# A change to a kernel

A Trainium2 kernel in raw Bass. Each change is traced through the code before it is run; then its result is given, and at the end why.

## The inputs

The reference program's inputs, by name, type and shape:

~~~text
x: float32 [8, 2048, 64]
adj: float32 [8, 2048, 2048]
nodemask: float32 [8, 2048]
L0_gnn_U: float32 [2048, 16]
L0_gnn_w_scale: float32 []
L1_gnn_W0: float32 [64, 128]
L1_gnn_b0: float32 [128]
L1_gnn_W1: float32 [128, 128]
L1_gnn_b1: float32 [128]
L1_gnn_W2: float32 [128, 128]
L1_gnn_b2: float32 [128]
L1_gnn_Wout: float32 [128, 64]
L1_gnn_bout: float32 [64]
L2_gnn_W_neighbors: float32 [64, 64]
L2_gnn_W_self: float32 [64, 64]
L2_gnn_bias: float32 [1, 64]
L3_gnn_kernel: float32 [64, 64]
~~~

## The kernel

This version passes the check below. Parts that the changes do not touch are left out, as marked.

~~~python
from contextlib import ExitStack
import numpy as np
import concourse.bass as bass
from concourse import mybir
def adjacency_stack_kernel(
    nc: bass.Bass,
    x: bass.AP,
    adj: bass.AP,
    nodemask: bass.AP,
    U: bass.AP,
    w_scale: bass.AP,
    W0: bass.AP,
    b0: bass.AP,
    W1: bass.AP,
    b1: bass.AP,
    W2: bass.AP,
    b2: bass.AP,
    Wout: bass.AP,
    bout: bass.AP,
    W_neighbors: bass.AP,
    W_self: bass.AP,
    bias: bass.AP,
    W_l3: bass.AP,
    out: bass.AP,
):
    fp32 = mybir.dt.float32
    bf16 = mybir.dt.bfloat16
    ALU = mybir.AluOpType
    ACT = mybir.ActivationFunctionType
    X = mybir.AxisListType.X
    B, N, C = x.shape
    HID = W1.shape[0]
    R = U.shape[1]
    P = 128
    T = N // P
    G = 4
    NG = T // G
    GN = G * P
    SLOTS = 4
    T_LOADS = T // SLOTS
    K_LOADS = (T - SLOTS) // SLOTS
    LOADS = T_LOADS + K_LOADS
    DMA = 16
    POOL_COLS = [704] + [1216] * (T - 1)
    DEG_EPS = 1e-12
    LN_EPS = 1e-5
    HALF = N // 2
    assert P == 2 * C and HID == P and T == 16 and NG == 4
    with ExitStack() as ctx:
        def sb(name, shape, dt=fp32):
            return ctx.enter_context(nc.sbuf_tensor(name, shape, dt))
        def sem(name):
            return ctx.enter_context(nc.semaphore(name))
        adjT = sb("adjT", [P, T, N])
        rows = sb("rows", [P, SLOTS, N])
        work = sb("work", [P, 3, N])
        ustat = sb("ustat", [P, N], bf16)
        umov = sb("umov", [P, N], bf16)
        xa = sb("xa", [P, T, C])
        xb = sb("xb", [P, T, C])
        w0s = sb("w0s", [P, HID])
        w1 = sb("w1", [P, HID])
        w2 = sb("w2", [P, HID])
# ... lines 64 to 69 left out
        b1b = sb("b1b", [P, HID])
        b2b = sb("b2b", [P, HID])
        boutb = sb("boutb", [P, C])
        biasb = sb("biasb", [P, C])
        wsc = sb("wsc", [P, 1])
        mask = sb("mask", [P, B, T])
# ... lines 76 to 78 left out
        colsum = sb("colsum", [P, T])
# ... lines 80 to 87 left out
        moments = sb("moments", [P, G, 2])
        var = sb("var", [P, G])
        rstd = sb("rstd", [P, G])
        xs = sb("xs", [P, 2, C])
        hT = work[:, 0, :]
        ys = work[:, 0, T * C:2 * T * C].rearrange("p (t c) -> p t c", c=C)
        msg = work[:, 1, :].rearrange("p (t d) -> p t d", d=HID)
        xT = work[:, 1, 0:T * C].rearrange("p (u n) -> p u n", n=P)
        agg = work[:, 2, 0:2 * GN].rearrange("p (s n) -> p s n", n=GN)
        yv = [work[:, 2, 1024 + i * 256:1280 + i * 256].rearrange("p (t c) -> p t c", c=C) for i in range(2)]
        x1m = xb
        x2b = work[:, 0, 0:T * C].rearrange("p (t c) -> p t c", c=C)
        diag = xb[:, :, :].rearrange("p (s t) c -> p s (t c)", s=2)
        adjT_flat = adjT[:, :, :].rearrange("p j i -> p (j i)")
        u_nat = adjT[:, 0, 0:T * R].rearrange("p (t r) -> p t r", r=R)
        u_rest = adjT[:, 1, 0:T * R].rearrange("p (t r) -> p t r", r=R)
        ustat_nat = adjT[:, 2, 0:HALF].bitcast(bf16).rearrange("p (t s r) -> p t s r", s=8, r=R)
        umov_nat = adjT[:, 3, 0:HALF].bitcast(bf16).rearrange("p (t s r) -> p t s r", s=8, r=R)
        ident_b = adjT[:, 4, 0:P // 2].bitcast(bf16)
        ps = ctx.enter_context(nc.psum_tensor("ps", [P, 8, 512], fp32))
# ... lines 108 to 119 left out
        half_summed = sem("half_summed")
        logits_done = sem("logits_done")
        sigmoid_done = sem("sigmoid_done")
        pool_added = sem("pool_added")
        dve_added = sem("dve_added")
# ... lines 125 to 129 left out
        acc_done = sem("acc_done")
        agg_ready = sem("agg_ready")
        hidden_done = sem("hidden_done")
        h_ready = sem("h_ready")
        diag_ready = sem("diag_ready")
        msg_done = sem("msg_done")
        msg_ready = sem("msg_ready")
        post_done = sem("post_done")
        post_read = sem("post_read")
        xT_done = sem("xT_done")
        xT_ready = sem("xT_ready")
        rowsum_ready = sem("rowsum_ready")
        dinv_ready = sem("dinv_ready")
        dinv_set = sem("dinv_set")
        bout_masked = sem("bout_masked")
        x1m_ready = sem("x1m_ready")
# ... lines 146 to 150 left out
        x_ready = sem("x_ready")
# ... lines 152 to 154 left out
        X_L0, X_L1, X_L2, X_L3, X_ALL = 0, NG, 2 * NG, 3 * NG, 4 * NG
        ACC_A, ACC_B, ACC_C, ACC_L2, ACC_L3, ACC_ALL = [i * NG for i in range(6)]
        AGG_L1, AGG_L2, AGG_L3, AGG_ALL = 2, 2 + NG, 2 + 2 * NG, 2 + 3 * NG
        all_rows = adj.rearrange("b n m -> (b n) m")
        def rows_of(b, J):
            at = b * N + J * P
            return all_rows[at:at + P, :] if isinstance(b, int) else all_rows[bass.ds(at, P), :]
        def nodes_of(a, b):
            v = a[b, :, :] if isinstance(b, int) else a[bass.ds(b, 1), :, :].rearrange("a n c -> (a n) c")
            return v.rearrange("(t p) c -> p t c", p=P)
        def T_loaded(b, I):
            return DMA * (b * LOADS + (I // SLOTS + 1))
        def K_loaded(b, J):
            if J >= T - SLOTS:
                return T_loaded(b, J)
            return DMA * (b * LOADS + (T_LOADS + (T - SLOTS - 1 - J) // SLOTS + 1))
        block = ctx.enter_context(nc.Block())
        @block.sync
        def _(sp):
            sp.dma_start(u_nat, U.rearrange("(t p) r -> p t r", p=P)).then_inc(u_loaded, DMA)
            def load_T(b, I):
                if I >= SLOTS:
                    sp.wait_ge(row_flipped, b * 2 * T + 2 * (I - SLOTS + 1))
                    sp.wait_ge(row_summed, b * 2 * T + 2 * (I - SLOTS + 1))
                sp.dma_start(rows[:, I % SLOTS, :], rows_of(b, I)).then_inc(row_loaded[I % SLOTS], DMA)
            def load_K(b, J, src):
                sp.wait_ge(pool_added, b * T + (T - SLOTS - J))
                sp.wait_ge(dve_added, b * T + (T - SLOTS - J))
                sp.wait_ge(half_summed, b * T + (T - SLOTS - J))
                sp.dma_start(rows[:, J % SLOTS, :], src).then_inc(row_loaded[J % SLOTS], DMA)
            def store(b, g):
                sp.wait_ge(x_ready, b * X_ALL + (X_L3 + g + 1))
                sp.dma_start(nodes_of(out, b)[:, g * G:(g + 1) * G, :],
                             xb[:, g * G:(g + 1) * G, :]).then_inc(stored, DMA)
# ... lines 189 to 196 left out
            for dst, src in ((w1, W1), (w2, W2), (wout, Wout)):
                sp.dma_start(dst[:, :], src).then_inc(const_loaded, DMA)
            for dst, src in ((b0b, b0), (b1b, b1), (b2b, b2), (boutb, bout)):
                sp.dma_start(dst[:, :], src.partition_broadcast(P)).then_inc(const_loaded, DMA)
            sp.dma_start(biasb[:, :], bias[0, :].partition_broadcast(P)).then_inc(const_loaded, DMA)
            sp.dma_start(wsc[:, :], w_scale.partition_broadcast(P)).then_inc(const_loaded, DMA)
            sp.dma_start(mask[:, :, :], nodemask).then_inc(const_loaded, DMA)
            for g in range(NG):
                sp.dma_start(xa[:, g * G:(g + 1) * G, :],
                             nodes_of(x, 0)[:, g * G:(g + 1) * G, :]).then_inc(x_loaded, DMA)
            for I in range(SLOTS, T):
                load_T(0, I)
            def batch(b, last, after=B):
                for J in range(T - SLOTS - 1, -1, -1):
                    at = after * N - (N - J * P)
                    load_K(b, J, all_rows[at:at + P, :] if last else all_rows[bass.ds(at, P), :])
                if not last:
                    sp.wait_ge(pool_added, b * T + T)
                    sp.wait_ge(dve_added, b * T + T)
                    sp.wait_ge(half_summed, b * T + T)
                    for I in (1, 2, 3, 0):
                        load_T(b + 1, I)
                    sp.wait_ge(x_ready, b * X_ALL + X_L3)
                    for g in (1, 2, 3, 0):
                        sp.dma_start(xa[:, g * G:(g + 1) * G, :],
                                     nodes_of(x, b + 1)[:, g * G:(g + 1) * G, :]).then_inc(x_loaded, DMA)
                for g in range(NG - 1):
                    if not last:
                        for I in range((g + 1) * G, (g + 2) * G):
                            load_T(b + 1, I)
                    store(b, g)
                store(b, NG - 1)
                sp.wait_ge(stored, (b + 1) * NG * DMA)
                sp.sem_inc(stores_over, 1)
            with sp.Fori(1, B) as after:
# ... lines 232 to 234 left out
        def _(pe):
# ... lines 236 to 245 left out
            def flip_row(b, I):
                pe.wait_ge(row_loaded[I % SLOTS], T_loaded(b, I))
                for h in range(2):
                    if I >= 1:
                        pe.wait_ge(adjT_ready, b * 2 * T + (2 * (I - 1) + h + 1))
                    for j in range(T // 2):
                        last = pe.transpose(ps[:, 4 + 2 * h + j // G, (j % G) * P:(j % G + 1) * P],
                                            rows[:, I % SLOTS, (h * T // 2 + j) * P:(h * T // 2 + j + 1) * P],
                                            ident[:, :])
                    last.then_inc(row_flipped, 1)
            def narrow(bank, g, feats, k):
                for o in range(2):
                    last = pe.matmul(ps[o * C:(o + 1) * C, bank, :], feats[:, k + o, :],
                                     adjT[:, k + o, g * GN:(g + 1) * GN], start=(k == 0), stop=(k + 2 == T))
                return last
            def wide(bank, g, k):
                return pe.matmul(ps[:, bank, :], msg[:, k, :], adjT[:, k, g * GN:(g + 1) * GN],
                                 start=(k == 0), stop=(k + 1 == T))
            def narrow_product(feats, g, bank):
                for k in range(0, T, 2):
                    last = narrow(bank, g, feats, k)
                last.then_inc(acc_done, 1)
            def post(ready, value, lhs, rhs, bank, at=0):
                pe.wait_ge(ready, value)
                for c in range(G):
                    last = pe.matmul(ps[:, bank, at + c * C:at + (c + 1) * C], lhs(c), rhs, start=True, stop=True)
                return last
            def batch(b, is_last):
                def product(i, half):
                    pe.wait_ge(xs_ready, b * T + (i + 1))
                    for o in range(2):
                        g = 2 * half + o
                        last = pe.matmul(ps[o * C:(o + 1) * C, half, :], xs[:, i % 2, :],
                                         work[:, i % 3, g * GN:(g + 1) * GN],
                                         start=(i == 0), stop=(i + 1 == T))
                    if half == 1:
                        last.then_inc(k_used, 1)
                pe.wait_ge(adjT_ready, b * 2 * T + 2 * T)
                for i in range(T):
                    J = T - 1 - i
# ... lines 286 to 303 left out
                def first_two(ready, base, feats, tail):
                    for q in range(NG):
                        pe.wait_ge(ready, base + (q + 1))
                        for g in range(2):
                            for k in range(q * G, (q + 1) * G, 2):
                                last = narrow(g, g, feats, k)
                            if q == NG - 1:
                                last.then_inc(acc_done, 1)
                        if q == 0:
                            tail()
                def hidden(g):
                    pe.wait_ge(agg_ready, b * AGG_ALL + (AGG_L1 + g + 1))
                    pe.wait_ge(diag_ready, b * NG + (g + 1))
                    if g >= 2:
                        pe.wait_ge(h_ready, b * 3 * NG + (g - 1))
                    pe.matmul(ps[:, 4 + g % 2, :], w0s[:, :], agg[:, g % 2, :], start=True, stop=False)
                    pe.matmul(ps[:, 4 + g % 2, :], b0b[:, :], diag[:, g % 2, :],
                              start=False, stop=True).then_inc(hidden_done, 1)
                def message(layer, g, w):
                    pe.wait_ge(h_ready, b * 3 * NG + (layer * NG + g + 1))
                    if g >= 2:
                        pe.wait_ge(msg_ready, b * 2 * NG + (layer * NG + g - 1))
                    for c in range(G):
                        t = g * G + c
                        last = pe.matmul(ps[:, 6 + g % 2, c * HID:(c + 1) * HID], hT[:, t * P:(t + 1) * P], w[:, :],
                                         start=True, stop=True)
                    last.then_inc(msg_done, 1)
                first_two(x_ready, b * X_ALL + X_L0, xa, lambda: None)
                narrow_product(xa, 2, 2)
                hidden(0)
                hidden(1)
                narrow_product(xa, 3, 3)
                hidden(2)
                message(0, 0, w1)
                message(0, 1, w1)
                hidden(3)
                message(0, 2, w1)
                message(0, 3, w1)
                for layer in range(2):
                    for q in range(NG):
                        pe.wait_ge(msg_ready, b * 2 * NG + (layer * NG + q + 1))
                        for g in range(2):
                            for k in range(q * G, (q + 1) * G):
                                last = wide(g, g, k)
                            if q == NG - 1:
                                last.then_inc(acc_done, 1)
                    for g in range(2, NG):
                        for k in range(T):
                            last = wide(g, g, k)
                        last.then_inc(acc_done, 1)
                        if layer == 1 and g == 2:
                            for gg in range(2):
                                out_layer(pe, b, gg)
                    if layer == 0:
                        for g in range(NG):
                            message(1, g, w2)
                out_layer(pe, b, 2)
                first_two(x_ready, b * X_ALL + X_L1, xa, lambda: out_layer(pe, b, 3))
                for v in range(2):
                    for u in range(v * G, (v + 1) * G):
                        last = pe.transpose(ps[:, 6 + v, (u % G) * P:(u % G + 1) * P],
                                            xa[:, 2 * u:2 * u + 2, :].rearrange("p t c -> p (t c)"), ident[:, :])
                    last.then_inc(xT_done, 1)
                def post_L2(g):
                    if g >= 2:
                        pe.wait_ge(post_read, b * X_ALL + (X_L2 + g - 1))
                    pe.wait_ge(xT_ready, b * 2 + (g // 2 + 1))
                    for v in range(G // 2):
                        pe.matmul(ps[:, 4 + g % 2, (G + 2 * v) * C:(G + 2 * v + 2) * C],
                                  xT[:, g * G // 2 + v, :], wss[:, :], start=True, stop=True)
                    post(agg_ready, b * AGG_ALL + (AGG_L2 + g + 1), lambda c: agg[:, g % 2, c * P:(c + 1) * P],
                         wns[:, :], 4 + g % 2).then_inc(post_done, 1)
# ... lines 376 to 383 left out
                def post_L3(g):
                    if g >= 1:
                        pe.wait_ge(post_read, b * X_ALL + (X_L3 + g))
                    post(agg_ready, b * AGG_ALL + (AGG_L3 + g + 1), lambda c: agg[:, g % 2, c * P:(c + 1) * P],
                         wks[:, :], 3).then_inc(post_done, 1)
# ... lines 389 to 407 left out
            def out_layer(pe, b, g):
                if g >= 2:
                    pe.wait_ge(post_read, b * X_ALL + (X_L1 + g - 1))
                post(h_ready, b * 3 * NG + (2 * NG + g + 1), lambda c: hT[:, (g * G + c) * P:(g * G + c + 1) * P],
                     wout[:, :], 4 + g % 2).then_inc(post_done, 1)
# ... lines 413 to 419 left out
        def _(act):
# ... lines 421 to 425 left out
            def keep_row(b, I):
                for h in range(2):
                    act.wait_ge(row_flipped, b * 2 * T + (2 * I + h + 1))
                    act.activation(adjT[:, h * T // 2:(h + 1) * T // 2, I * P:(I + 1) * P],
                                   ps[:, 4 + 2 * h:6 + 2 * h, :].rearrange("p a (j n) -> p (a j) n", n=P),
                                   ACT.Copy).then_inc(adjT_ready, 1)
            def batch(b, is_last):
                def scale_features(i):
                    J = T - 1 - i
                    act.wait_ge(d_ready, b * T + (i + 1))
                    if i == 0:
                        act.wait_ge(x_loaded, (b + 1) * (NG * DMA))
                    if i >= 2:
                        act.wait_ge(k_used, b * T + (i - 1))
                    act.activation(xs[:, i % 2, :], xa[:, J, :], ACT.Copy, scale=dl0[:, J:J + 1]).then_inc(xs_ready, 1)
                for i in range(T):
# ... lines 442 to 447 left out
                    J = T - 1 - i
                    act.wait_ge(row_loaded[J % SLOTS], K_loaded(b, J))
                    if i == 0:
                        act.wait_ge(dve_added, b * T + 1)
                    act.activation(ps[:, 2:4, :].rearrange("p a n -> p (a n)"), rows[:, J % SLOTS, HALF:N], ACT.Copy,
                                   accum_out=rowpart[:, 1, J:J + 1]).then_inc(half_summed, 1)
                    act.wait_ge(half_summed, b * T + (i + 1))
                scale_features(T - 1)
                act.wait_ge(k_used, b * T + T)
                for half in range(2):
                    act.activation(agg[:, half, :], ps[:, half, :], ACT.Copy).then_inc(agg_ready, 1)
                def keep_agg(acc, g, bank):
                    act.wait_ge(acc_done, b * ACC_ALL + (acc + g + 1))
                    act.activation(agg[:, g % 2, :], ps[:, bank, :], ACT.Copy).then_inc(agg_ready, 1)
                def relu(src, g):
                    act.activation(hT[:, g * GN:(g + 1) * GN], ps[:, src, :], ACT.Relu).then_inc(h_ready, 1)
                keep_agg(ACC_A, 0, 0)
                keep_agg(ACC_A, 1, 1)
                for g in range(2):
                    act.wait_ge(hidden_done, b * NG + (g + 1))
                    relu(4 + g, g)
                keep_agg(ACC_A, 2, 2)
                keep_agg(ACC_A, 3, 3)
                for g in range(2, NG):
                    act.wait_ge(hidden_done, b * NG + (g + 1))
                    relu(4 + g % 2, g)
                for acc in (ACC_B, ACC_C):
                    for g in range(NG):
                        act.wait_ge(acc_done, b * ACC_ALL + (acc + g + 1))
                        relu(g, g)
                keep_agg(ACC_L2, 0, 0)
                keep_agg(ACC_L2, 1, 1)
                for v in range(2):
                    act.wait_ge(xT_done, b * 2 + (v + 1))
                    act.activation(xT[:, v * G:(v + 1) * G, :], ps[:, 6 + v, :].rearrange("p (u n) -> p u n", n=P),
                                   ACT.Copy).then_inc(xT_ready, 1)
                for g in range(2, NG):
                    act.wait_ge(post_done, b * X_ALL + (X_L2 + g - 1))
                    keep_agg(ACC_L2, g, g)
                for g in range(NG):
                    if g >= 2:
                        act.wait_ge(post_done, b * X_ALL + (X_L3 + g - 1))
                    keep_agg(ACC_L3, g, g % 3)
                    if not is_last:
# ... lines 492 to 499 left out
        def _(dve):
            steps = [0]
            def link(instruction):
                steps[0] += 1
                instruction.then_inc(dve_step, 1)
                dve.wait_ge(dve_step, steps[0])
            def restart():
                dve.sem_clear(dve_step)
                steps[0] = 0
# ... lines 509 to 521 left out
            restart()
            def sum_row(b, I):
                dve.wait_ge(row_loaded[I % SLOTS], T_loaded(b, I))
                dve.reduce_sum(rowpart[:, 0, I:I + 1], rows[:, I % SLOTS, 0:HALF], X).then_inc(row_summed, 2)
            def over(stat):
                return stat.unsqueeze(2).to_broadcast([P, G, C])
            def layer_norm(b, base, g, dst):
                y = yv[g % 2]
                for c in range(G):
                    last = dve.bn_stats(stats[:, c, :], y[:, c, :])
                link(last)
                for c in range(G):
                    last = dve.bn_aggr(moments[:, c, :], stats[:, c, :])
                link(last)
                dve.tensor_scalar(var[:, :], moments[:, :, 1], LN_EPS, None, ALU.add).then_inc(var_ready, 1)
                dve.wait_ge(rstd_ready, b * X_ALL + (base + g + 1))
                for c in range(G):
                    last = dve.tensor_scalar(dst[:, g * G + c, :], y[:, c, :], moments[:, c, 0:1], rstd[:, c:c + 1],
                                             ALU.subtract, ALU.mult)
                last.then_inc(x_ready, 1)
                dve.wait_ge(x_ready, b * X_ALL + (base + g + 1))
            def batch(b, is_last):
                def add_row(i):
                    J = T - 1 - i
                    if i == 0:
                        dve.wait_ge(adjT_ready, b * 2 * T + 2 * T)
                    if i >= 3:
                        dve.wait_ge(k_used, b * T + (i - 2))
                    dve.wait_ge(row_loaded[J % SLOTS], K_loaded(b, J))
                    cut = POOL_COLS[i]
                    dve.tensor_add(work[:, i % 3, cut:N], rows[:, J % SLOTS, cut:N],
                                   adjT[:, J, cut:N]).then_inc(dve_added, 1)
                add_row(0)
                for i in range(T):
                    J = T - 1 - i
# ... lines 557 to 574 left out
                def result(base, g, bank):
                    dve.wait_ge(post_done, b * X_ALL + (base + g + 1))
                    return ps[:, bank, 0:G * C].rearrange("p (t c) -> p t c", c=C)
                def seen(base, g):
                    dve.wait_ge(post_read, b * X_ALL + (base + g + 1))
                def grp(a, g):
                    return a[:, g * G:(g + 1) * G]
# ... lines 582 to 588 left out
                def diag_of(g):
                    if g >= 2:
                        dve.wait_ge(hidden_done, b * NG + (g - 1))
                    dve.tensor_mul(diag[:, g % 2, :].rearrange("p (t n) -> p t n", n=P),
                                   ident[:, :].unsqueeze(1).to_broadcast([P, G, P]),
                                   grp(rowsum, g).unsqueeze(2).to_broadcast([P, G, P])).then_inc(diag_ready, 1)
                def sum_columns(lo, hi):
                    for j in range(lo, hi):
                        last = dve.reduce_sum(colsum[:, j:j + 1], adjT[:, j, :], X)
                    return last
                def keep_message(layer, g, biases):
                    dve.wait_ge(msg_done, b * 2 * NG + (layer * NG + g + 1))
                    dve.tensor_add(msg[:, g * G:(g + 1) * G, :], ps[:, 6 + g % 2, :].rearrange("p (t d) -> p t d", d=HID),
                                   biases[:, :].unsqueeze(1).to_broadcast([P, G, HID])).then_inc(msg_ready, 1)
                diag_of(0)
                diag_of(1)
                sum_columns(0, 5)
                diag_of(2)
                diag_of(3)
                for g in range(NG):
                    keep_message(0, g, b1b)
                sum_columns(5, T - 1)
                link(sum_columns(T - 1, T))
                zero, safe, keep = tiny[:, 0, :], tiny[:, 1, :], tiny[:, 2, :]
                link(dve.tensor_scalar(zero, colsum[:, :], 0.0, None, ALU.is_equal))
                link(dve.tensor_add(safe, colsum[:, :], zero))
                link(dve.reciprocal(safe, safe))
                link(dve.tensor_scalar(keep, zero, -1.0, 1.0, ALU.mult, ALU.add))
                link(dve.tensor_mul(invdeg[:, :], safe, keep))
                link(dve.tensor_scalar(safe, rowsum[:, :], 1.0, None, ALU.add))
                link(dve.tensor_scalar(keep, safe, 0.0, None, ALU.is_gt))
                dve.tensor_scalar(safe, safe, 1e-37, None, ALU.max).then_inc(rowsum_ready, 1)
                dve.wait_ge(dinv_ready, b + 1)
                dve.tensor_mul(dinv[:, :], dinv[:, :], keep).then_inc(dinv_set, 1)
                dve.wait_ge(dinv_set, b + 1)
                dve.wait_ge(acc_done, b * ACC_ALL + (ACC_B + NG))
                for g in range(NG):
                    keep_message(1, g, b2b)
                mask_b = mask[:, b, :] if isinstance(b, int) else \
                    mask[:, bass.ds(b, 1), :].rearrange("p a t -> p (a t)")
                for g in range(NG):
                    r = result(X_L1, g, 4 + g % 2)
                    dve.tensor_mul(yv[g % 2], r, over(grp(mask_b, g))).then_inc(post_read, 1)
                    seen(X_L1, g)
                    if g == 0:
                        dve.wait_ge(x1m_ready, b + 1)
                    link(dve.tensor_add(yv[g % 2], yv[g % 2], x1m[:, g * G:(g + 1) * G, :]))
                    layer_norm(b, X_L1, g, xa)
                for g in range(NG):
                    r = result(X_L2, g, 4 + g % 2)
                    link(dve.tensor_mul(yv[g % 2], r, over(grp(invdeg, g))))
                    dve.tensor_add(yv[g % 2], yv[g % 2], ps[:, 4 + g % 2, G * C:2 * G * C]
                                   .rearrange("p (t c) -> p t c", c=C)).then_inc(post_read, 1)
                    seen(X_L2, g)
                    dve.wait_ge(x2b_ready, b * NG + (g + 1))
# ... lines 644 to 653 left out
                    sum_row(b + 1, (NG - 1) * G)
                post_L3(b, NG - 1, result, seen, grp)
                if not is_last:
                    for I in range((NG - 1) * G + 1, T):
                        sum_row(b + 1, I)
                restart()
            def post_L3(b, g, result, seen, grp):
                r = result(X_L3, g, 3)
                dve.tensor_mul(yv[g % 2], r, over(grp(dinv, g))).then_inc(post_read, 1)
                seen(X_L3, g)
                link(dve.scalar_tensor_tensor(yv[g % 2], yv[g % 2], 0.0, xb[:, g * G:(g + 1) * G, :], ALU.max, ALU.add))
                layer_norm(b, X_L3, g, xb)
            for I in range(T):
# ... lines 667 to 671 left out
        def _(pool):
            pool.memset(wss[:, :], 0.0).then_inc(wss_cleared, 1)
            pool.memset(ident[:, :], 0.0).then_inc(ident_step, 1)
            pool.wait_ge(ident_step, 1)
            pool.affine_select(out=ident[:, :], in_=ident[:, :], compare_op=ALU.not_equal, fill=1.0, base=0,
                               pattern=[[-1, P]], channel_multiplier=1).then_inc(ident_step, 1)
            pool.wait_ge(ident_step, 2)
            pool.tensor_copy(ident_b, ident[:, :]).then_inc(ident_step, 1)
            def power(dst, base, cols, done):
                pool.tensor_tensor(dst, base, neghalf[:, 0:cols], ALU.pow).then_inc(done, 1)
            def batch(b, is_last):
                def add_row(i):
                    J = T - 1 - i
                    if i >= 3:
                        pool.wait_ge(k_used, b * T + (i - 2))
                    pool.wait_ge(row_loaded[J % SLOTS], K_loaded(b, J))
                    cut = POOL_COLS[i]
                    pool.tensor_add(work[:, i % 3, 0:cut], rows[:, J % SLOTS, 0:cut],
                                    adjT[:, J, 0:cut]).then_inc(pool_added, 1)
# ... lines 691 to 693 left out
                for i in range(T):
                    J = T - 1 - i
                    pool.wait_ge(deg_ready, b * T + (i + 1))
                    power(dl0[:, J:J + 1], deg[:, J:J + 1], 1, d_ready)
                    if i + 2 < T:
                        add_row(i + 2)
                def norm(base, g):
                    pool.wait_ge(var_ready, b * X_ALL + (base + g + 1))
                    power(rstd[:, :], var[:, :], G, rstd_ready)
                def add_bias(g):
                    pool.wait_ge(x_ready, b * X_ALL + (X_L1 + g + 1))
                    pool.tensor_add(x2b[:, g * G:(g + 1) * G, :], xa[:, g * G:(g + 1) * G, :],
                                    biasb[:, :].unsqueeze(1).to_broadcast([P, G, C])).then_inc(x2b_ready, 1)
                for g in range(NG):
                    norm(X_L0, g)
                pool.wait_ge(rowsum_ready, b + 1)
                power(dinv[:, :], tiny[:, 1, :], T, dinv_ready)
                pool.wait_ge(hidden_done, (b + 1) * NG)
                mask_b = mask[:, b, :] if isinstance(b, int) else \
                    mask[:, bass.ds(b, 1), :].rearrange("p a t -> p (a t)")
                pool.wait_ge(x_ready, b * X_ALL + (X_L0 + NG))
                pool.tensor_mul(x1m[:, :, :], boutb[:, :].unsqueeze(1).to_broadcast([P, T, C]),
                                mask_b.unsqueeze(2).to_broadcast([P, T, C])).then_inc(bout_masked, 1)
                pool.wait_ge(bout_masked, b + 1)
                pool.tensor_add(x1m[:, :, :], x1m[:, :, :], xa[:, :, :]).then_inc(x1m_ready, 1)
                for g in range(NG):
                    norm(X_L1, g)
                    if g >= 1:
                        add_bias(g - 1)
                add_bias(NG - 1)
                for g in range(NG):
                    norm(X_L2, g)
                    if g == 0:
                        pool.wait_ge(dinv_set, b + 1)
                    pool.wait_ge(x_ready, b * X_ALL + (X_L2 + g + 1))
                    pool.tensor_mul(ys[:, g * G:(g + 1) * G, :], xb[:, g * G:(g + 1) * G, :],
                                    dinv[:, g * G:(g + 1) * G].unsqueeze(2).to_broadcast([P, G, C]))\
                        .then_inc(ys_ready, 1)
                    pool.wait_ge(acc_done, b * ACC_ALL + (ACC_L2 + g + 1))
                    for k in range(g * G, (g + 1) * G):
                        block_kk = adjT_flat[:, k * (N + P):k * (N + P) + P]
# ... lines 735 to 742 left out
CONSTS = 8 + 3 + 4 + 2 + 1
_INS = ['x', 'adj', 'nodemask', 'L0_gnn_U', 'L0_gnn_w_scale', 'L1_gnn_W0', 'L1_gnn_b0', 'L1_gnn_W1', 'L1_gnn_b1',
        'L1_gnn_W2', 'L1_gnn_b2', 'L1_gnn_Wout', 'L1_gnn_bout', 'L2_gnn_W_neighbors', 'L2_gnn_W_self',
        'L2_gnn_bias', 'L3_gnn_kernel']
def kernel(**inputs):
# ... lines 748 to 751 left out
    for name in _INS:
# ... lines 753 to 758 left out
        args.append(nc.dram_tensor(f"in_{name}", a.shape, mybir.dt.from_np(a.dtype), kind="ExternalInput").ap())
    shape = inputs['x'].shape
    args.append(nc.dram_tensor("out_x", shape, mybir.dt.float32, kind="ExternalOutput").ap())
# ... lines 762 to 765 left out
~~~

## The check

Each version is built for the chip and then run in the instruction-level simulator with its race detector on. The run must end, and the outputs must be finite and agree with the reference within bounds. A version can fail by a data race, a semaphore race, a deadlock, NaN or inf, wrong values, a read of memory that it has not written, or a refusal by the build. The simulator fills memory that was never written with NaN and refuses most reads of bytes that still belong to an earlier tile.

## Change 1, to the kernel above

~~~diff
--- before.py
+++ after.py
@@ -24,6 +24,7 @@
     out: bass.AP,
 ):
     fp32 = mybir.dt.float32
+    fp32r = mybir.dt.float32r
     bf16 = mybir.dt.bfloat16
     ALU = mybir.AluOpType
     ACT = mybir.ActivationFunctionType
@@ -40,8 +41,14 @@
     T_LOADS = T // SLOTS
     K_LOADS = (T - SLOTS) // SLOTS
     LOADS = T_LOADS + K_LOADS
+    HI_SLOTS, LO_SLOTS = 4, 3
+    TILES = NG * T // 2
+    LO_POOL = TILES // LO_SLOTS
+    LO_DVE = TILES - LO_POOL
     DMA = 16
     POOL_COLS = [704] + [1216] * (T - 1)
+    ACT_COLS = 9
+    POOL_NORMS = [17, 26]
     DEG_EPS = 1e-12
     LN_EPS = 1e-5
     HALF = N // 2
@@ -52,8 +59,15 @@
         def sem(name):
             return ctx.enter_context(nc.semaphore(name))
         adjT = sb("adjT", [P, T, N])
+        rows_at = nc.sbuf_base
         rows = sb("rows", [P, SLOTS, N])
+        work_at = nc.sbuf_base
         work = sb("work", [P, 3, N])
+        assert work_at == rows_at + SLOTS * N * 4
+        adj_hi = nc.alloc_sbuf_tensor_at("adj_hi", [P, HI_SLOTS, 2, GN], fp32r, offset=rows_at)
+        adj_lo = nc.alloc_sbuf_tensor_at("adj_lo", [P, LO_SLOTS, 2, GN], fp32r, offset=rows_at + HI_SLOTS * 2 * GN * 4)
+        msg_hi = nc.alloc_sbuf_tensor_at("msg_hi", [P, T, HID], fp32r, offset=work_at + N * 4)
+        msg_lo = nc.alloc_sbuf_tensor_at("msg_lo", [P, T, HID], fp32r, offset=work_at + 2 * N * 4)
         ustat = sb("ustat", [P, N], bf16)
         umov = sb("umov", [P, N], bf16)
         xa = sb("xa", [P, T, C])
@@ -91,13 +105,15 @@
         xs = sb("xs", [P, 2, C])
         hT = work[:, 0, :]
         ys = work[:, 0, T * C:2 * T * C].rearrange("p (t c) -> p t c", c=C)
-        msg = work[:, 1, :].rearrange("p (t d) -> p t d", d=HID)
         xT = work[:, 1, 0:T * C].rearrange("p (u n) -> p u n", n=P)
-        agg = work[:, 2, 0:2 * GN].rearrange("p (s n) -> p s n", n=GN)
-        yv = [work[:, 2, 1024 + i * 256:1280 + i * 256].rearrange("p (t c) -> p t c", c=C) for i in range(2)]
+        agg = work[:, 2, HALF:HALF + 2 * GN].rearrange("p (s n) -> p s n", n=GN)
+        yv = [work[:, 2, i * G * C:(i + 1) * G * C].rearrange("p (t c) -> p t c", c=C) for i in range(2)]
+        yv_L1 = [rows[:, SLOTS - 1, HALF + i * G * C:HALF + (i + 1) * G * C].rearrange("p (t c) -> p t c", c=C)
+                 for i in range(2)]
         x1m = xb
         x2b = work[:, 0, 0:T * C].rearrange("p (t c) -> p t c", c=C)
         diag = xb[:, :, :].rearrange("p (s t) c -> p s (t c)", s=2)
+        msg = diag
         adjT_flat = adjT[:, :, :].rearrange("p j i -> p (j i)")
         u_nat = adjT[:, 0, 0:T * R].rearrange("p (t r) -> p t r", r=R)
         u_rest = adjT[:, 1, 0:T * R].rearrange("p (t r) -> p t r", r=R)
@@ -133,7 +149,14 @@
         h_ready = sem("h_ready")
         diag_ready = sem("diag_ready")
         msg_done = sem("msg_done")
+        msg_whole = sem("msg_whole")
+        msg_hi_ready = sem("msg_hi_ready")
         msg_ready = sem("msg_ready")
+        hi_ready = sem("hi_ready")
+        lo_dve_ready = sem("lo_dve_ready")
+        lo_pool_ready = sem("lo_pool_ready")
+        tile_used = sem("tile_used")
+        columns_summed = sem("columns_summed")
         post_done = sem("post_done")
         post_read = sem("post_read")
         xT_done = sem("xT_done")
@@ -162,6 +185,19 @@
         def nodes_of(a, b):
             v = a[b, :, :] if isinstance(b, int) else a[bass.ds(b, 1), :, :].rearrange("a n c -> (a n) c")
             return v.rearrange("(t p) c -> p t c", p=P)
+        def hi_free(b, layer, n):
+            if n >= HI_SLOTS:
+                return b * 2 * TILES + (layer * TILES + n - HI_SLOTS + 1)
+            last = max(m for m in range(TILES) if m % HI_SLOTS == n % HI_SLOTS)
+            return b * 2 * TILES + (last + 1) if layer else None
+        def lo_free(b, layer, n):
+            if n >= LO_SLOTS:
+                return b * 2 * TILES + (layer * TILES + n - LO_SLOTS + 1)
+            last = max(m for m in range(TILES) if m % LO_SLOTS == n % LO_SLOTS)
+            return b * 2 * TILES + (last + 1) if layer else None
+        def piece(n):
+            g, u = n // (T // 2), n % (T // 2)
+            return adjT[:, 2 * u:2 * u + 2, g * GN:(g + 1) * GN]
         def T_loaded(b, I):
             return DMA * (b * LOADS + (I // SLOTS + 1))
         def K_loaded(b, J):
@@ -211,11 +247,11 @@
                     at = after * N - (N - J * P)
                     load_K(b, J, all_rows[at:at + P, :] if last else all_rows[bass.ds(at, P), :])
                 if not last:
-                    sp.wait_ge(pool_added, b * T + T)
-                    sp.wait_ge(dve_added, b * T + T)
-                    sp.wait_ge(half_summed, b * T + T)
-                    for I in (1, 2, 3, 0):
+                    sp.wait_ge(acc_done, b * ACC_ALL + (ACC_C + NG))
+                    for I in (1, 2, 0):
                         load_T(b + 1, I)
+                    sp.wait_ge(x_ready, b * X_ALL + X_L2)
+                    load_T(b + 1, SLOTS - 1)
                     sp.wait_ge(x_ready, b * X_ALL + X_L3)
                     for g in (1, 2, 3, 0):
                         sp.dma_start(xa[:, g * G:(g + 1) * G, :],
@@ -258,9 +294,23 @@
                     last = pe.matmul(ps[o * C:(o + 1) * C, bank, :], feats[:, k + o, :],
                                      adjT[:, k + o, g * GN:(g + 1) * GN], start=(k == 0), stop=(k + 2 == T))
                 return last
-            def wide(bank, g, k):
-                return pe.matmul(ps[:, bank, :], msg[:, k, :], adjT[:, k, g * GN:(g + 1) * GN],
-                                 start=(k == 0), stop=(k + 1 == T))
+            def wide_piece(b, layer, n):
+                g, u, h, l = n // (T // 2), n % (T // 2), n % HI_SLOTS, n % LO_SLOTS
+                first = layer * TILES + n + 1
+                pe.wait_ge(hi_ready, b * 2 * TILES + first)
+                if l == LO_SLOTS - 1:
+                    pe.wait_ge(lo_pool_ready, b * 2 * LO_POOL + (layer * LO_POOL + n // LO_SLOTS + 1))
+                else:
+                    pe.wait_ge(lo_dve_ready, b * 2 * LO_DVE + (layer * LO_DVE + n - n // LO_SLOTS + 1))
+                for o in range(2):
+                    k = 2 * u + o
+                    pe.matmul(ps[:, g, :], msg_hi[:, k, :], adj_hi[:, h, o, :], start=(k == 0), stop=False)
+                    pe.matmul(ps[:, g, :], msg_hi[:, k, :], adj_lo[:, l, o, :], start=False, stop=False)
+                    last = pe.matmul(ps[:, g, :], msg_lo[:, k, :], adj_hi[:, h, o, :], start=False, stop=(k + 1 == T))
+                last.then_inc(tile_used, 1)
+                if u == T // 2 - 1:
+                    pe.wait_ge(tile_used, b * 2 * TILES + first)
+                    pe.sem_inc(acc_done, 1)
             def narrow_product(feats, g, bank):
                 for k in range(0, T, 2):
                     last = narrow(bank, g, feats, k)
@@ -322,7 +372,7 @@
                 def message(layer, g, w):
                     pe.wait_ge(h_ready, b * 3 * NG + (layer * NG + g + 1))
                     if g >= 2:
-                        pe.wait_ge(msg_ready, b * 2 * NG + (layer * NG + g - 1))
+                        pe.wait_ge(msg_whole, b * 2 * NG + (layer * NG + g - 1))
                     for c in range(G):
                         t = g * G + c
                         last = pe.matmul(ps[:, 6 + g % 2, c * HID:(c + 1) * HID], hT[:, t * P:(t + 1) * P], w[:, :],
@@ -335,29 +385,20 @@
                 narrow_product(xa, 3, 3)
                 hidden(2)
                 message(0, 0, w1)
+                hidden(3)
                 message(0, 1, w1)
-                hidden(3)
-                message(0, 2, w1)
-                message(0, 3, w1)
-                for layer in range(2):
-                    for q in range(NG):
-                        pe.wait_ge(msg_ready, b * 2 * NG + (layer * NG + q + 1))
-                        for g in range(2):
-                            for k in range(q * G, (q + 1) * G):
-                                last = wide(g, g, k)
-                            if q == NG - 1:
-                                last.then_inc(acc_done, 1)
-                    for g in range(2, NG):
-                        for k in range(T):
-                            last = wide(g, g, k)
-                        last.then_inc(acc_done, 1)
-                        if layer == 1 and g == 2:
-                            for gg in range(2):
-                                out_layer(pe, b, gg)
-                    if layer == 0:
-                        for g in range(NG):
-                            message(1, g, w2)
-                out_layer(pe, b, 2)
+                for layer, w in enumerate((w1, w2)):
+                    if layer == 1:
+                        message(1, 0, w)
+                        message(1, 1, w)
+                    for n in range(TILES):
+                        if n < T // 2 and n % 2 == 0:
+                            pe.wait_ge(msg_ready, b * 2 * NG + (layer * NG + n // 2 + 1))
+                        wide_piece(b, layer, n)
+                        if n in (1, 3):
+                            message(layer, n // 2 + 2, w)
+                        if layer == 1 and n % (T // 2) == 2 and n > T // 2:
+                            out_layer(pe, b, n // (T // 2) - 1)
                 first_two(x_ready, b * X_ALL + X_L1, xa, lambda: out_layer(pe, b, 3))
                 for v in range(2):
                     for u in range(v * G, (v + 1) * G):
@@ -461,8 +502,15 @@
                     act.activation(agg[:, g % 2, :], ps[:, bank, :], ACT.Copy).then_inc(agg_ready, 1)
                 def relu(src, g):
                     act.activation(hT[:, g * GN:(g + 1) * GN], ps[:, src, :], ACT.Relu).then_inc(h_ready, 1)
+                def sum_columns(lo, hi):
+                    for j in range(lo, hi):
+                        act.activation(adj_hi[:, 0:2, :, :].rearrange("p s a n -> p (s a n)"), adjT[:, j, :], ACT.Copy,
+                                       accum_out=colsum[:, j:j + 1]).then_inc(columns_summed, 1)
+                        act.wait_ge(columns_summed, b * ACT_COLS + (j + 1))
+                sum_columns(0, 6)
                 keep_agg(ACC_A, 0, 0)
                 keep_agg(ACC_A, 1, 1)
+                sum_columns(6, ACT_COLS)
                 for g in range(2):
                     act.wait_ge(hidden_done, b * NG + (g + 1))
                     relu(4 + g, g)
@@ -471,10 +519,31 @@
                 for g in range(2, NG):
                     act.wait_ge(hidden_done, b * NG + (g + 1))
                     relu(4 + g % 2, g)
-                for acc in (ACC_B, ACC_C):
-                    for g in range(NG):
-                        act.wait_ge(acc_done, b * ACC_ALL + (acc + g + 1))
-                        relu(g, g)
+                def round_adj(layer, n):
+                    free = hi_free(b, layer, n)
+                    if free is not None:
+                        act.wait_ge(tile_used, free)
+                    act.activation(adj_hi[:, n % HI_SLOTS, :, :], piece(n), ACT.Copy).then_inc(hi_ready, 1)
+                def round_msg(layer, g):
+                    act.wait_ge(msg_whole, b * 2 * NG + (layer * NG + g + 1))
+                    act.activation(msg_hi[:, g * G:(g + 1) * G, :].rearrange("p t d -> p (t d)"), msg[:, g % 2, :],
+                                   ACT.Copy).then_inc(msg_hi_ready, 1)
+                for layer, acc in enumerate((ACC_B, ACC_C)):
+                    for n in range(TILES):
+                        round_adj(layer, n)
+                        if layer == 1 and n == 2:
+                            act.wait_ge(acc_done, b * ACC_ALL + (ACC_B + NG))
+                            relu(NG - 1, NG - 1)
+                        if layer == 0 and n < NG:
+                            round_msg(layer, n)
+                        if layer == 1 and 2 <= n < 2 + NG:
+                            round_msg(layer, n - 2)
+                        g = n // (T // 2) - 1
+                        if n % (T // 2) == 2 and g >= 0:
+                            act.wait_ge(acc_done, b * ACC_ALL + (acc + g + 1))
+                            relu(g, g)
+                act.wait_ge(acc_done, b * ACC_ALL + (ACC_C + NG))
+                relu(NG - 1, NG - 1)
                 keep_agg(ACC_L2, 0, 0)
                 keep_agg(ACC_L2, 1, 1)
                 for v in range(2):
@@ -525,7 +594,7 @@
                 dve.reduce_sum(rowpart[:, 0, I:I + 1], rows[:, I % SLOTS, 0:HALF], X).then_inc(row_summed, 2)
             def over(stat):
                 return stat.unsqueeze(2).to_broadcast([P, G, C])
-            def layer_norm(b, base, g, dst):
+            def layer_norm(b, base, g, dst, yv=yv):
                 y = yv[g % 2]
                 for c in range(G):
                     last = dve.bn_stats(stats[:, c, :], y[:, c, :])
@@ -598,17 +667,25 @@
                     return last
                 def keep_message(layer, g, biases):
                     dve.wait_ge(msg_done, b * 2 * NG + (layer * NG + g + 1))
-                    dve.tensor_add(msg[:, g * G:(g + 1) * G, :], ps[:, 6 + g % 2, :].rearrange("p (t d) -> p t d", d=HID),
-                                   biases[:, :].unsqueeze(1).to_broadcast([P, G, HID])).then_inc(msg_ready, 1)
+                    if g >= 2:
+                        dve.wait_ge(msg_ready, b * 2 * NG + (layer * NG + g - 1))
+                    dve.tensor_add(msg[:, g % 2, :].rearrange("p (t d) -> p t d", d=HID),
+                                   ps[:, 6 + g % 2, :].rearrange("p (t d) -> p t d", d=HID),
+                                   biases[:, :].unsqueeze(1).to_broadcast([P, G, HID])).then_inc(msg_whole, 1)
+                def rest_of_adj(layer, n):
+                    dve.wait_ge(hi_ready, b * 2 * TILES + (layer * TILES + n + 1))
+                    free = lo_free(b, layer, n)
+                    if free is not None:
+                        dve.wait_ge(tile_used, free)
+                    dve.tensor_sub(adj_lo[:, n % LO_SLOTS, :, :], piece(n),
+                                   adj_hi[:, n % HI_SLOTS, :, :].bitcast(fp32)).then_inc(lo_dve_ready, 1)
                 diag_of(0)
                 diag_of(1)
-                sum_columns(0, 5)
+                sum_columns(ACT_COLS, T - 3)
                 diag_of(2)
                 diag_of(3)
-                for g in range(NG):
-                    keep_message(0, g, b1b)
-                sum_columns(5, T - 1)
-                link(sum_columns(T - 1, T))
+                link(sum_columns(T - 3, T))
+                dve.wait_ge(columns_summed, (b + 1) * ACT_COLS)
                 zero, safe, keep = tiny[:, 0, :], tiny[:, 1, :], tiny[:, 2, :]
                 link(dve.tensor_scalar(zero, colsum[:, :], 0.0, None, ALU.is_equal))
                 link(dve.tensor_add(safe, colsum[:, :], zero))
@@ -621,19 +698,19 @@
                 dve.wait_ge(dinv_ready, b + 1)
                 dve.tensor_mul(dinv[:, :], dinv[:, :], keep).then_inc(dinv_set, 1)
                 dve.wait_ge(dinv_set, b + 1)
-                dve.wait_ge(acc_done, b * ACC_ALL + (ACC_B + NG))
-                for g in range(NG):
-                    keep_message(1, g, b2b)
-                mask_b = mask[:, b, :] if isinstance(b, int) else \
-                    mask[:, bass.ds(b, 1), :].rearrange("p a t -> p (a t)")
-                for g in range(NG):
-                    r = result(X_L1, g, 4 + g % 2)
-                    dve.tensor_mul(yv[g % 2], r, over(grp(mask_b, g))).then_inc(post_read, 1)
-                    seen(X_L1, g)
-                    if g == 0:
-                        dve.wait_ge(x1m_ready, b + 1)
-                    link(dve.tensor_add(yv[g % 2], yv[g % 2], x1m[:, g * G:(g + 1) * G, :]))
-                    layer_norm(b, X_L1, g, xa)
+                for layer, biases in enumerate((b1b, b2b)):
+                    for n in range(TILES):
+                        if n % LO_SLOTS < LO_SLOTS - 1:
+                            rest_of_adj(layer, n)
+                        if layer == 0 and n < NG:
+                            keep_message(layer, n, biases)
+                        if layer == 1 and 1 <= n < 1 + NG:
+                            keep_message(layer, n - 1, biases)
+                        g = n // (T // 2) - 2
+                        if layer == 1 and n % (T // 2) == 0 and g >= 0:
+                            post_L1(b, g, result, seen, grp)
+                post_L1(b, 2, result, seen, grp)
+                post_L1(b, 3, result, seen, grp)
                 for g in range(NG):
                     r = result(X_L2, g, 4 + g % 2)
                     link(dve.tensor_mul(yv[g % 2], r, over(grp(invdeg, g))))
@@ -657,6 +734,16 @@
                     for I in range((NG - 1) * G + 1, T):
                         sum_row(b + 1, I)
                 restart()
+            def post_L1(b, g, result, seen, grp):
+                mask_b = mask[:, b, :] if isinstance(b, int) else \
+                    mask[:, bass.ds(b, 1), :].rearrange("p a t -> p (a t)")
+                r = result(X_L1, g, 4 + g % 2)
+                dve.tensor_mul(yv_L1[g % 2], r, over(grp(mask_b, g))).then_inc(post_read, 1)
+                seen(X_L1, g)
+                if g == 0:
+                    dve.wait_ge(x1m_ready, b + 1)
+                link(dve.tensor_add(yv_L1[g % 2], yv_L1[g % 2], x1m[:, g * G:(g + 1) * G, :]))
+                layer_norm(b, X_L1, g, xa, yv_L1)
             def post_L3(b, g, result, seen, grp):
                 r = result(X_L3, g, 3)
                 dve.tensor_mul(yv[g % 2], r, over(grp(dinv, g))).then_inc(post_read, 1)
@@ -708,19 +795,41 @@
                     norm(X_L0, g)
                 pool.wait_ge(rowsum_ready, b + 1)
                 power(dinv[:, :], tiny[:, 1, :], T, dinv_ready)
-                pool.wait_ge(hidden_done, (b + 1) * NG)
+                def rest_of_msg(layer, g):
+                    pool.wait_ge(msg_hi_ready, b * 2 * NG + (layer * NG + g + 1))
+                    pool.tensor_sub(msg_lo[:, g * G:(g + 1) * G, :].rearrange("p t d -> p (t d)"), msg[:, g % 2, :],
+                                    msg_hi[:, g * G:(g + 1) * G, :].rearrange("p t d -> p (t d)").bitcast(fp32))\
+                        .then_inc(msg_ready, 1)
+                def rest_of_adj(layer, n):
+                    pool.wait_ge(hi_ready, b * 2 * TILES + (layer * TILES + n + 1))
+                    free = lo_free(b, layer, n)
+                    if free is not None:
+                        pool.wait_ge(tile_used, free)
+                    pool.tensor_sub(adj_lo[:, n % LO_SLOTS, :, :], piece(n),
+                                    adj_hi[:, n % HI_SLOTS, :, :].bitcast(fp32)).then_inc(lo_pool_ready, 1)
                 mask_b = mask[:, b, :] if isinstance(b, int) else \
                     mask[:, bass.ds(b, 1), :].rearrange("p a t -> p (a t)")
-                pool.wait_ge(x_ready, b * X_ALL + (X_L0 + NG))
-                pool.tensor_mul(x1m[:, :, :], boutb[:, :].unsqueeze(1).to_broadcast([P, T, C]),
-                                mask_b.unsqueeze(2).to_broadcast([P, T, C])).then_inc(bout_masked, 1)
-                pool.wait_ge(bout_masked, b + 1)
-                pool.tensor_add(x1m[:, :, :], x1m[:, :, :], xa[:, :, :]).then_inc(x1m_ready, 1)
-                for g in range(NG):
+                for layer in range(2):
+                    for g in range(NG):
+                        rest_of_msg(layer, g)
+                        if g == 1:
+                            rest_of_adj(layer, LO_SLOTS - 1)
+                    for n in range(2 * LO_SLOTS - 1, TILES, LO_SLOTS):
+                        rest_of_adj(layer, n)
+                        if layer == 1 and n == 2 * LO_SLOTS - 1:
+                            pool.wait_ge(msg_ready, (b + 1) * 2 * NG)
+                            pool.tensor_mul(x1m[:, :, :], boutb[:, :].unsqueeze(1).to_broadcast([P, T, C]),
+                                            mask_b.unsqueeze(2).to_broadcast([P, T, C])).then_inc(bout_masked, 1)
+                        if layer == 1 and n == 3 * LO_SLOTS - 1:
+                            pool.wait_ge(bout_masked, b + 1)
+                            pool.tensor_add(x1m[:, :, :], x1m[:, :, :], xa[:, :, :]).then_inc(x1m_ready, 1)
+                        if layer == 1 and n in POOL_NORMS:
+                            norm(X_L1, POOL_NORMS.index(n))
+                for g in range(len(POOL_NORMS), NG):
                     norm(X_L1, g)
-                    if g >= 1:
-                        add_bias(g - 1)
-                add_bias(NG - 1)
+                    add_bias(g - len(POOL_NORMS))
+                for g in range(NG - len(POOL_NORMS), NG):
+                    add_bias(g)
                 for g in range(NG):
                     norm(X_L2, g)
                     if g == 0:
~~~

### Trace

1. The diff in order.
- Constants: TILES=4·16/2=32, HI_SLOTS=4, LO_SLOTS=3, LO_POOL=10, LO_DVE=22, ACT_COLS=9, POOL_NORMS=[17,26].
- Aliases: adj_hi, adj_lo over rows; msg_hi over work[1]; msg_lo over work[2].
- agg moves to work[2] columns 1024..2047, yv to 0..511; yv_L1 is in rows slot 3; msg aliases diag (xb).
- New semaphores, and helpers hi_free, lo_free, piece.
- SP: next-batch row loads wait on acc_done and x_ready.
- PE: wide_piece (three fp32r matmuls per k), messages reordered.
- ACT: columns 0..8, round_adj, round_msg, interleaved relu.
- DVE: rest_of_adj, two-slot msg, post_L1 interleaved.
- Pool: rest_of_msg, rest_of_adj, x1m and norms interleaved.

2. Bytes. rows is 4·8192=32768 bytes. adj_hi is 4·2·512·4=16384, exactly rows slots 0 and 1. adj_lo starts there and takes 12288: slot 2 plus columns 0..1023 of slot 3. yv_L1 takes slot 3 columns 1024..1535, so it is disjoint from adj_lo. msg_hi and msg_lo are 8192 each, exactly work[1] and work[2]. No new space is taken.

3. Do the first writes into these aliases meet old readers? ACT's `sum_columns` scribbles on adj_hi slots 0 and 1, which is rows slot 0. ACT has passed `act.wait_ge(k_used, b * T + T)`. The last product needed xs_ready, hence d_ready through the degree chain, part of which is left out. K row J=0 was added by Pool and DVE before product 15 could read work. The same wait covers adjT, since PE waited for all 2T adjT_ready. The scratch writes and round_adj are on one engine with a columns_summed wait after each. Columns 0..5, 6..8 on ACT and 9..12, 13..15 on DVE make 16, and `dve.wait_ge(columns_summed, (b + 1) * ACT_COLS)` precedes the use.

4. msg on top of diag. keep_message(0,0) overwrites slot 0, last read by hidden(2), which PE issues before message(0,0). keep_message(0,1) overwrites slot 1, read by hidden(3), now moved before message(0,1). Matmuls complete in program order by the Trainium skill's TensorE page, so msg_done 1 and 2 cover both. For g=2 and 3 DVE waits msg_ready 1 and 2, after Pool's subtraction, which itself followed ACT's read. For layer 1, g=0, msg_done 5 follows PE's wait for msg_ready 4. Closed.

5. msg_lo on top of agg. Group 2 writes columns 1024..1535, agg slot 0, read by hidden(2); group 3 takes agg slot 1. rest_of_msg(0,2) needs msg_hi_ready 3, hence msg_whole 3, hence message(0,2), issued after hidden(3). Layer 1 rewrites msg_hi only after `act.wait_ge(acc_done, b * ACC_ALL + (ACC_B + NG))` at n=2, when all 32 tiles of layer 0 have ended. msg_lo follows through msg_hi_ready.

6. Does layer 0 start up without a cycle?
- ACT n=0 rounds tile 0, then waits msg_whole 1. DVE does tile 0, then keep_message 0. Pool gives msg_ready 1.
- DVE does tile 1 and keep_message 1; PE runs tiles 0 and 1, then message(0,2). DVE at n=2 keeps it (msg_done 3, msg_ready 1).
- ACT rounded tile 2 before round_msg(2), so Pool's rest_of_adj(0,2), placed after two rest_of_msg, can run. PE tile 2 needs lo_pool 1.
- DVE tile 3 is its third: 3-1+1=3, and slot 0 needs tile_used 1. PE tile 3, message(0,3), keep_message 3, round_msg 3, rest_of_msg 3, then Pool tile 5.
- Middle: ACT at n=10 waits acc_done B+1, tiles 0..7, all rounded already. Last: tile 31 wants lo_dve 31-10+1=22; tile 29 wants lo_pool 10.

7. Layer 1 crossover. Hi slots 0..3 need tile_used 29..32; lo slots 0,1,2 need 31,32,30. ACT rounds 0..2, then relu(3), then round_msg(1,0) against msg_whole 5, which DVE gives at n=1. PE message(1,0) and (1,1) want h_ready 5 and 6, given at n=10 and 18 of layer 0; message(1,2) wants 7 from n=26. DVE n=3 waits hi_ready 36, after round_msg(1,0), and tile_used 33, which is layer 1's tile 0. DVE n=4 waits tile_used 34, then msg_done 8, and message(1,3) follows tile 3 with h_ready 8. No cycle.

8. post_L1 in the middle. DVE at n=16 has done tile 16, then waits post_done from out_layer(0), issued after PE tile 10 with ACT's relu(0) at n=10. It then waits rstd_ready, given at Pool n=17. Pool 17 needs hi_ready 50 and tile_used 32+15, so tile 14; DVE has already supplied tiles to 16. At n=24 DVE waits for Pool 26, which needs tile 23 finished; DVE tile 24 is supplied, Pool tile 23 too. ACT tile 26 is rounded before its acc_done wait. out_layer(2) at n=26 needs post_read 1, given. Counts close.

9. x1m overwrites xb while msg lives there. Pool waits msg_ready (b+1)·8, after every msg read. The removed hidden_done and x_ready waits are implied: PE waited x_ready 4 and completed all hidden products before message traffic. `x1m_ready` is waited before the first L1 write of xa. add_bias 0..3 write hT groups 0 and 1 (256 columns each), read by out_layer 0 and 1, which precede X_L1 groups 0 and 1.

10. PSUM. Tiles of group g write bank g. Banks 0..3 were read by keep_agg before hidden(0..3). Layer 1 reuses bank g after relu(g) of layer 0, implied by h_ready 5..8 before messages, all before tile 16. The first matmul alone has start; hi·hi, hi·lo, lo·hi accumulate in one open group per bank. The bank 4/5 reuses in `out_layer` and the bank 6/7 reuses in `message`, for g >= 2, hang on post_read and msg_whole.

11. acc_done by `pe.sem_inc`. A bare increment could run ahead of the matmul, but `pe.wait_ge(tile_used, ... first)` stands before it. Four per layer keeps ACC_ALL at 20.

12. Next batch. SP loads slots 1,2,0 after ACC_C+4: all tiles ended, with DVE and Pool reads of adj_hi before them. Slot 3 waits x_ready X_L2 = 8, past the last yv_L1 read. Flips and sums of b+1 are partly left out; no printed line needs row 3 earlier.

13. Legality. DVE and Pool subtract SBUF operands into fp32r SBUF outputs; ACT rounds into fp32r. Matmuls pair fp32r with fp32r, N=512, one bank. The dropped lo·lo term is tiny, so values should hold. The skill does not say how the builder treats an fp32r output with accum_out; colsum itself is fp32.

14. Weighing. No fault was reached. The riskiest access is msg on diag's bytes, closed by hidden(3) before message(0,1) and the msg_ready waits. What remains is builder acceptance of the fp32r aliases and the unprinted lines. The forecast is a pass.

Verdict before the run: it passes the check (chance of passing: 80 in 100).

### Result

The version passed the check.

## Why change 1 passed

A near version failed with a data race:

~~~text
PsumBankConflict: PSUM bank conflict (core 0): PE WRITE(ps) and the earlier DVE READ(ps) both use PSUM bank 4, partitions 0-31, and nothing orders them: the earlier instruction is DVE instruction #264 and engine PE is only synchronized with DVE instructions through #263.
Prior Instruction I-6083 : DVE TensorTensor out=[dt.float32@rows_set+7168:[[8192, 128], [1, 256]]] in=[dt.float32@ps_set+2048:[[4096, 128], [1, 256]], dt.float32@mask_set:R[DVE_tmp_6086][[128, 128], [1, 4], [0, 64]]] op=AluOpType.mult  update:S[post_read]++1
[cut]
~~~

From that version to this one:

~~~diff
--- before.py
+++ after.py
@@ -249,6 +249,8 @@
                 if not last:
                     sp.wait_ge(acc_done, b * ACC_ALL + (ACC_C + NG))
-                    for I in (1, 2, 3, 0):
+                    for I in (1, 2, 0):
                         load_T(b + 1, I)
+                    sp.wait_ge(x_ready, b * X_ALL + X_L2)
+                    load_T(b + 1, SLOTS - 1)
                     sp.wait_ge(x_ready, b * X_ALL + X_L3)
                     for g in (1, 2, 3, 0):
@@ -398,5 +400,4 @@
                         if layer == 1 and n % (T // 2) == 2 and n > T // 2:
                             out_layer(pe, b, n // (T // 2) - 1)
-                out_layer(pe, b, 2)
                 first_two(x_ready, b * X_ALL + X_L1, xa, lambda: out_layer(pe, b, 3))
                 for v in range(2):
~~~

The layer-1 output product is where this could most easily break. `out_layer` writes bank `4 + g % 2`, so g=0 and g=2 share bank 4. It must run once per group.

In the passing version the test `n % (T // 2) == 2 and n > T // 2` fires at n=10, 18 and 26, giving g=0, 1 and 2. The lambda in `first_two` gives g=3. The old `out_layer(pe, b, 2)` after the loop is gone.

The near version keeps that call, so g=2 runs twice. Both calls wait for post_read X_L1+1, which is the g=0 read. The second call can therefore rewrite bank 4 while DVE reads the first g=2 result.

The message fits this. The read starts at ps element 2048 (bank 4), is multiplied by the mask, and goes to rows element 7168, which is `yv_L1[0]`. The pair is likely the g=2 read and the repeated g=2 product. That PE may not write a bank another engine is reading is stated by the message and by the Trainium skill's PSUM page. The extra call would also put post_done one ahead (not run).

The other hunk guards `yv_L1`, in rows slot 3. Its load now waits for x_ready X_L2, after all four L1 norms. The near version loaded it at ACC_C+NG, when post_L1(3) could still be running. That race is likely but not in the message.

On a chip. No chip run of this version is shown, and a pass in the simulator leaves that open.

The trace in hindsight. The forecast was right. Steps 8, 10 and 12 carry it, but no step counts all the `out_layer` calls: step 8 places g=2 at n=26 and never notes that the old call after the loop was removed. That count is the difference from the near version that the message concerns; the other difference is the slot 3 load. Step 12 does close the slot 3 load with the right line and value, 8.

Step 8 is loose in one number: "needs post_read 1, given". The wait is X_L1+1, which is 5 in batch 0; the ordering drawn from it stands.

Step 9 is false where it says that PE completed all hidden products before message traffic: `message(0, 0, w1)` is issued before `hidden(3)`, as step 4 has it. Its conclusion stands, because Pool's wait for msg_ready (b+1)·8 comes after `message(0, 1, w1)`, which follows `hidden(3)`.

Step 3 leaned on the left-out degree chain, and step 12 on left-out flips and sums. The result settles step 13's doubt for this build: the fp32r aliases and the ACT column sums with `accum_out` were accepted.

To carry over. When a call is moved from after a loop into it, list every trip that fires it and confirm that each group runs once, because a repeated product passes the same wait and rewrites a bank still being read. Where scratch is placed in a DMA load slot, check that the load waits for the scratch's last reader.
